# A change to a kernel

A Trainium2 kernel in Tile. Each change is traced through the code before it is run; then its result is given, and at the end why.

## The reference

~~~python
import numpy as np
import jax
import jax.numpy as jnp
def _softmax(x, axis=-1):
    return jax.nn.softmax(x, axis=axis)
def _gelu(x):
    return jax.nn.gelu(x, approximate=True)
def _silu(x):
    return jax.nn.silu(x)
def _sigmoid(x):
    return jax.nn.sigmoid(x)
def _layernorm(x, axis=-1, eps=1e-05):
    m = jnp.mean(x, axis=axis, keepdims=True)
    v = jnp.var(x, axis=axis, keepdims=True)
    return (x - m) / jnp.sqrt(v + eps)
def _scatter_add(tgt, idx, src, axis=0):
    return tgt.at[idx].add(src)
def _segment_sum(src, seg, n):
    return jax.ops.segment_sum(src, seg, n)
kernel_name = 'mk_gnn_preln_d2_gnn_r8_844b83'
def setup_inputs(seed: int=0):
    np.random.seed(seed)
    _w = jnp.asarray
    def _rec_inputs():
        import jax
        import jax.numpy as jnp
        _gk = jax.random.key(seed)
        x = -0.0002117 + 1 * jax.random.normal(jax.random.fold_in(_gk, 1), (6250, 512), jnp.float32)
        src = jax.random.randint(jax.random.fold_in(_gk, 2), (100000,), 0, 6250, jnp.int32)
        dst = jnp.minimum((6250 * jax.random.uniform(jax.random.fold_in(_gk, 3), (100000,)) ** 2.0).astype(jnp.int32), 49999)
        _o = jnp.argsort(dst, stable=True)
        src = src[_o]
        dst = dst[_o]
        edge_attr_8 = jax.random.uniform(jax.random.fold_in(_gk, 13), (100000, 8), jnp.float32, 0.0, 1)
        return (x, src, dst, edge_attr_8)
    x, src, dst, edge_attr_8 = _rec_inputs()
    def _L0_gnn_setup():
        import jax, jax.numpy as jnp
        import numpy as np
        N = 6250
        E = 100000
        IN_DIM = 512
        OUT_DIM = 64
        NUM_HEADS = 8
        NEG_SLOPE = 0.2
        key = jax.random.key(seed)
        ks = jax.random.split(key, 8)
        feat = jax.random.normal(ks[0], (N, IN_DIM), dtype=jnp.float32)
        dist = jax.random.uniform(ks[1], (E, NUM_HEADS), dtype=jnp.float32)
        src = jax.random.randint(ks[2], (E,), 0, N, dtype=jnp.int32)
        dst = jax.random.randint(ks[3], (E,), 0, N, dtype=jnp.int32)
        W = jax.random.normal(ks[4], (NUM_HEADS * OUT_DIM, IN_DIM), dtype=jnp.float32) / np.sqrt(IN_DIM)
        b = jax.random.normal(ks[5], (NUM_HEADS * OUT_DIM,), dtype=jnp.float32) * 0.01
        w_att_src = jax.random.normal(ks[6], (NUM_HEADS, OUT_DIM), dtype=jnp.float32)
        w_att_dst = jax.random.normal(ks[7], (NUM_HEADS, OUT_DIM), dtype=jnp.float32)
        return {'feat': feat, 'dist': dist, 'src': src, 'dst': dst, 'W': W, 'b': b, 'w_att_src': w_att_src, 'w_att_dst': w_att_dst}
    _L0_gnn_all = _L0_gnn_setup()
    _L0_gnn_in = {k: v for k, v in _L0_gnn_all.items() if k in ('W', 'b', 'w_att_src', 'w_att_dst')}
    del _L0_gnn_all
    def _L1_gnn_setup():
        import jax, jax.numpy as jnp
        import numpy as np
        N_NODES = 1250
        N_EDGES = 20000
        IN_DIM = 512
        OUT_DIM = 512
        LN_EPS = 1e-05
        key = jax.random.key(seed)
        k_x, k_src, k_ws, k_wn = jax.random.split(key, 4)
        x = jax.random.normal(k_x, (N_NODES, IN_DIM), dtype=jnp.float32)
        edge_src = jax.random.randint(k_src, (N_EDGES,), 0, N_NODES, dtype=jnp.int32)
        edge_dst = jnp.repeat(jnp.arange(N_NODES, dtype=jnp.int32), N_EDGES // N_NODES)
        deg = jnp.full((N_NODES,), float(N_EDGES // N_NODES), dtype=jnp.float32)
        scale = 1.0 / np.sqrt(IN_DIM)
        W_self = jax.random.normal(k_ws, (OUT_DIM, IN_DIM), dtype=jnp.float32) * scale
        W_neigh = jax.random.normal(k_wn, (OUT_DIM, IN_DIM), dtype=jnp.float32) * scale
        bias = jnp.zeros((OUT_DIM,), dtype=jnp.float32)
        gamma = jnp.ones((OUT_DIM,), dtype=jnp.float32)
        beta = jnp.zeros((OUT_DIM,), dtype=jnp.float32)
        return {'x': x, 'edge_src': edge_src, 'edge_dst': edge_dst, 'deg': deg, 'W_self': W_self, 'W_neigh': W_neigh, 'bias': bias, 'gamma': gamma, 'beta': beta}
    _L1_gnn_all = _L1_gnn_setup()
    _L1_gnn_in = {k: v for k, v in _L1_gnn_all.items() if k in ('W_self', 'W_neigh', 'bias', 'gamma', 'beta')}
    del _L1_gnn_all
    return {'x': x, 'src': src, 'dst': dst, 'edge_attr_8': edge_attr_8, 'L0_gnn_W': _L0_gnn_in['W'], 'L0_gnn_b': _L0_gnn_in['b'], 'L0_gnn_w_att_src': _L0_gnn_in['w_att_src'], 'L0_gnn_w_att_dst': _L0_gnn_in['w_att_dst'], 'L1_gnn_W_self': _L1_gnn_in['W_self'], 'L1_gnn_W_neigh': _L1_gnn_in['W_neigh'], 'L1_gnn_bias': _L1_gnn_in['bias'], 'L1_gnn_gamma': _L1_gnn_in['gamma'], 'L1_gnn_beta': _L1_gnn_in['beta']}
def reference(x, src, dst, edge_attr_8, L0_gnn_W, L0_gnn_b, L0_gnn_w_att_src, L0_gnn_w_att_dst, L1_gnn_W_self, L1_gnn_W_neigh, L1_gnn_bias, L1_gnn_gamma, L1_gnn_beta):
    import jax
    import jax.numpy as jnp
    def _L0_gnn_ref(feat, dist, src, dst, W, b, w_att_src, w_att_dst):
        import jax, jax.numpy as jnp
        import numpy as np
        N = 6250
        E = 100000
        IN_DIM = 512
        OUT_DIM = 64
        NUM_HEADS = 8
        NEG_SLOPE = 0.2
        h = jax.nn.leaky_relu(feat @ W.T + b, negative_slope=NEG_SLOPE)
        h = h.reshape(N, NUM_HEADS, OUT_DIM)
        e_src = jnp.sum(h * w_att_src, axis=-1)
        e_dst = jnp.sum(h * w_att_dst, axis=-1)
        e = jax.nn.leaky_relu(e_src[src] + e_dst[dst], negative_slope=NEG_SLOPE)
        m = jax.ops.segment_max(e, dst, num_segments=N)
        ex = jnp.exp(e - m[dst])
        s = jax.ops.segment_sum(ex, dst, num_segments=N)
        a = ex / s[dst] * dist
        msg = h[src] * a[:, :, None]
        out = jax.ops.segment_sum(msg, dst, num_segments=N)
        return out.reshape(N, NUM_HEADS * OUT_DIM)
    def _L1_gnn_ref(x, edge_src, edge_dst, deg, W_self, W_neigh, bias, gamma, beta):
        import jax, jax.numpy as jnp
        import numpy as np
        N_NODES = 1250
        N_EDGES = 20000
        IN_DIM = 512
        OUT_DIM = 512
        LN_EPS = 1e-05
        n = x.shape[0]
        h_self = jnp.einsum('nd,od->no', x, W_self)
        neigh_sum = jax.ops.segment_sum(x[edge_src], edge_dst, num_segments=n)
        neigh_mean = neigh_sum / jnp.maximum(deg, 1.0)[:, None]
        h_neigh = jnp.einsum('nd,od->no', neigh_mean, W_neigh)
        h = h_self + h_neigh + bias
        mu = jnp.mean(h, axis=-1, keepdims=True)
        var = jnp.mean(jnp.square(h - mu), axis=-1, keepdims=True)
        h = (h - mu) * jax.lax.rsqrt(var + LN_EPS)
        return h * gamma + beta
    deg = jnp.maximum(jax.ops.segment_sum(jnp.ones(dst.shape, jnp.float32), dst, num_segments=6250), 1.0)
    h = jnp.maximum(_layernorm(x, axis=-1), 0.0)
    x = x + _L0_gnn_ref(h, edge_attr_8, src, dst, L0_gnn_W, L0_gnn_b, L0_gnn_w_att_src, L0_gnn_w_att_dst)
    h = jnp.maximum(_layernorm(x, axis=-1), 0.0)
    x = x + _L1_gnn_ref(h, src, dst, deg, L1_gnn_W_self, L1_gnn_W_neigh, L1_gnn_bias, L1_gnn_gamma, L1_gnn_beta)
    return x
_drawn_inputs = setup_inputs
def setup_inputs(seed=0):
    import zlib
    import numpy as np
    out = dict(_drawn_inputs(seed))
    spreads = {'L1_gnn_bias': (0.0, 0.1), 'L1_gnn_gamma': (1.0, 0.2), 'L1_gnn_beta': (0.0, 0.1)}
    factors = {'L0_gnn_b': 8.0}
    for name, (base, spread) in spreads.items():
        noise = np.random.default_rng([zlib.crc32(name.encode()), seed]).standard_normal(out[name].shape)
        drawn = base * np.exp(spread * noise) if base else spread * noise
        out[name] = jnp.asarray(drawn.astype(out[name].dtype))
    for name, factor in factors.items():
        out[name] = (out[name] * factor).astype(out[name].dtype)
    return out
~~~

## The kernel

This version passes the check below. Parts that the changes do not touch are left out, as marked.

~~~python
from contextlib import ExitStack
import concourse.bass as bass
import concourse.tile as tile
from concourse import mybir
from concourse.bass import ds
from concourse._compat import with_exitstack
FT = mybir.dt.float32
FR = mybir.dt.float32r
I32 = mybir.dt.int32
AF = mybir.ActivationFunctionType
OP = mybir.AluOpType
AX = mybir.AxisListType
N, D, E, H = 6250, 512, 100000, 8
NT = 49
NP = 57 * 128
SPARE = 49
NQ = 4
NL = 196
ES = NL * 128
T = 3
NW = 66
# ... lines 22 to 30 left out
LATES = 7
# ... lines 32 to 39 left out
def gnn_kernel(ctx, tc, x, srcp, dstp, attrp, wt0, b0, wsrc, wdst, wts, wtn, bias1, gamma1, beta1, out):
    nc = tc.nc
    V, A, G, S, P = nc.vector, nc.scalar, nc.gpsimd, nc.sync, nc.tensor
    order = ExitStack()
    order.enter_context(tc.manual_schedule())
    def dram(name, shape, dt=FT):
        return nc.dram_tensor(name, shape, dt, kind="Internal").ap()
    h0_d = dram("h0_d", [NT * 128, RW])
    ed_d = dram("ed_d", [NT * 128, H])
# ... lines 49 to 51 left out
    h1_d = dram("h1_d", [NP, D])
    con = ctx.enter_context(tc.tile_pool(name="con", bufs=1))
    m_ = [0]
    ps = ctx.enter_context(tc.tile_pool(name="ps", bufs=1, space=bass.MemoryType.PSUM))
    def bank(tag, bufs=1):
        if tag == "m":
            m_[0] ^= 1
            tag, bufs = ("b", "f")[m_[0]], 1
        return ps.tile([128, 512], FT, name="ps_" + tag, tag=tag, bufs=bufs)
# ... lines 61 to 64 left out
    def step(gen):
        return next(gen, None)
    pro = ExitStack()
    wp = pro.enter_context(tc.tile_pool(name="wp", bufs=1))
    A.preload_act_table_set("natural_log_exp_and_others")
    jp = wp.tile([128, 128], I32, name="jp")
    G.iota(jp, pattern=[[1, 128]], base=0, channel_multiplier=-1)
# ... lines 72 to 74 left out
    G.iota(iota, pattern=[[1, 256]], base=0, channel_multiplier=0, allow_small_or_imprecise_dtypes=True)
# ... lines 76 to 82 left out
    V.tensor_reduce(diag[:, 0:H], ident[:, 0:NQ * H].rearrange("p (q c) -> p c q", q=NQ), axis=AX.X, op=OP.add)
    V.tensor_copy(diag[:, H:H + 1], diag[:, 0:1])
    qm = con.tile([128, NQ], FT, name="qm")
    V.tensor_reduce(qm, ident[:, 0:NQ * H].rearrange("p (q c) -> p q c", q=NQ), axis=AX.X, op=OP.add)
    rhsf = []
    for i in range(2):
        t_ = con.tile([128, H + 1], FT, name=f"rhsf{i}")
        V.tensor_copy(t_, diag)
        rhsf.append(t_)
    exs = []
    for i in range(2):
        t_ = con.tile([128, T, NQ, H + 1], FT, name=f"ex{i}")
        V.memset(t_, 1.0)
        exs.append(t_)
    edb = []
    for i in range(6):
        t_ = con.tile([128, NQ * H], FT, name=f"edb{i}")
        G.memset(t_, 0.0)
        edb.append(t_)
# ... lines 102 to 104 left out
    def pad_rows():
        zrow = wp.tile([128, D + 16], FT, name="zrow")
        G.memset(zrow, 0.0)
        a, n = divmod(NP - N, 128)
# ... lines 109 to 114 left out
    ones2 = con.tile([2, 128], FR, name="ones2")
    V.tensor_copy(ones2, ones[0:2, :])
    def load_rows(tmp, src, eng=A):
        b2 = tmp.tile([128, D], FT, name="tmp_b")[0:2]
        eng.dma_start(b2, bass.AP(tensor=src.tensor, offset=src.offset, ap=[[0, 2], [1, D]]))
        return b2
    def split_rows(keep, tmp, b2, name, eng=V):
        hi = tmp.tile([128, D], FR, name="tmp_hi")[0:2]
# ... lines 123 to 126 left out
        rows = keep.tile([2, D], FR, name=name + "_rows")
# ... lines 128 to 130 left out
    def load_weight(tmp, w, name, eng=A):
        raw = tmp.tile([128, 4, D], FT, name=name + "_raw", bufs=1)
# ... lines 133 to 135 left out
    def split_weight(keep, raw, name, engs=(V, V, V, V)):
        hi = keep.tile([128, 4, D], FR, name=name + "_whi")
        lo = keep.tile([128, 4, D], FR, name=name + "_wlo")
        for k in range(4):
            A.activation(hi[:, k], raw[:, k], AF.Copy)
            engs[k].tensor_tensor(out=lo[:, k], in0=raw[:, k], in1=hi[:, k].bitcast(FT), op=OP.subtract)
        return hi, lo
    def rstd_of(pool, var, width, name, dest=None, n=None):
        n = n or width
        v, y, t_ = (pool.tile([128, width], FT, name=name + "_" + c)[:, 0:n] for c in "vyt")
        V.tensor_scalar(v, var, EPS, None, op0=OP.add)
        yield
        A.activation(y, v, AF.Ln)
        A.activation(y, y, AF.Exp, scale=-0.5)
        yield
        V.tensor_tensor(out=t_, in0=y, in1=y, op=OP.mult)
        yield
        V.tensor_tensor(out=t_, in0=t_, in1=v, op=OP.mult)
        yield
        V.tensor_scalar(t_, t_, -0.5, 1.5, op0=OP.mult, op1=OP.add)
        yield
        dest = y if dest is None else dest
        V.tensor_tensor(out=dest, in0=y, in1=t_, op=OP.mult)
        yield
        return dest
    idx = con.tile([128, NQ, NL], I32, name="idx")
# ... lines 162 to 172 left out
    dpool = pro.enter_context(tc.tile_pool(name="dpool", bufs=2))
    tmp = pro.enter_context(tc.tile_pool(name="tmp", bufs=1))
# ... lines 175 to 179 left out
    def load_x(g):
        n, t0 = sizes[g], first[g]
        xg[g] = dpool.tile([128, 5, D], FT, name="xg", bufs=4)
# ... lines 183 to 189 left out
    for i, w in enumerate((wsrc, wdst)):
        S.dma_start(watt[:, i], bass.AP(tensor=w.tensor, offset=w.offset, ap=[[0, 128], [1, D]]))
    load_x(3)
    ip = pro.enter_context(tc.tile_pool(name="ip", bufs=1))
    bqi = ip.tile([128, 3], I32, name="bqi")
    S.dma_start(bqi, bass.AP(tensor=dstp.tensor, offset=dstp.offset + 1 + E // 4, ap=[[0, 128], [E // 4, 3]]),
# ... lines 196 to 208 left out
    def i_convert():
        A.activation(dnf, dn, AF.Copy)
        yield
        A.activation(dpf, dp, AF.Copy)
# ... lines 213 to 240 left out
    def i_load():
        for q in range(NQ):
            sreg[q] = 0 if q == 0 else S.value_load(sint[0:1, q:q + 1], min_val=0, max_val=E)
            for t_, src, o in ((sn, srcp, 0), (dnn, dstp, 1), (dpp, dstp, 0)):
                S.dma_start(t_[:, q], src[ds(sreg[q] + o, ES)].rearrange("(f p e) -> p f e", p=98, e=128))
# ... lines 246 to 262 left out
    def i_float():
        for a_, b_ in ((dnnf, dnn), (snf, sn), (dppf, dpp)):
            for q in range(0, NQ, 2):
                A.activation(a_[:, q:q + 2], b_[:, q:q + 2], AF.Copy)
                yield
    dstt = ip.tile([128, NQ, NL], FT, name="dstt")
    def i_turn(srcs, dest, f):
# ... lines 270 to 273 left out
        A.activation(dest[:, :, f * 98:f * 98 + 98], pv, AF.Copy)
        yield
    def i_pen():
        pen = ip.tile([98, NQ, 2, 128], FT, name="pen_n")
        G.tensor_tensor(out=pen, in0=dnnf, in1=dppf, op=OP.subtract)
        yield
        yield
        G.tensor_scalar(pen, pen, 0.0, -BIG, op0=OP.is_gt, op1=OP.mult)
# ... lines 282 to 313 left out
    def i_rel():
        w = NW - 1
        for q in range(NQ):
            p_, q2 = divmod(q, 2)
            G.tensor_tensor(out=dsr[:, 0:w, p_, :, q2], in0=dstt[:, q, 0:w * T].rearrange("p (w j) -> p w j", j=T),
                            in1=bbs[:, q, 0:w].unsqueeze(2).to_broadcast([128, w, T]), op=OP.subtract)
            G.tensor_tensor(out=dsr[:, w, p_, 0:1, q2], in0=dstt[:, q, w * T:w * T + 1], in1=bbs[:, q, w:w + 1],
                            op=OP.subtract)
            yield
    def i_shift():
        for q in range(NQ):
            p_, q2 = divmod(q, 2)
            r = slice(64 * q2, 64 * q2 + 64)
# ... lines 327 to 341 left out
    sl = {}
    def i_slot1():
        G.iota(sl_at, pattern=[[SB, 10], [1, SA_]], base=S0, channel_multiplier=0, allow_small_or_imprecise_dtypes=True)
        G.iota(spare, pattern=[[0, 16], [1, 8]], base=SPARE, channel_multiplier=0, allow_small_or_imprecise_dtypes=True)
# ... lines 346 to 369 left out
        V.tensor_reduce(km[:, 0:1], kc, axis=AX.X, op=OP.max)
# ... lines 371 to 373 left out
        V.tensor_scalar(late, pcol[0:R], float(NT), 1000.0, op0=OP.is_ge, op1=OP.mult)
# ... lines 375 to 377 left out
        sl.update(rk=rk, key=key, jk=jk)
        yield
        yield
    def i_slot2():
        p = bank("s")
        P.transpose(p[0:R, 0:R], sl["key"].to_broadcast([R, R]), ident[0:R, 0:R])
        yield
        pos = ip.tile([R, 1], FT, name="pos")
        V.tensor_scalar(sl["jk"][:, 0:R], p[0:R, 0:R], sl["key"], 0.0, op0=OP.is_lt, op1=OP.add, accum_out=pos)
# ... lines 387 to 391 left out
        P.matmul(p2[0:R, 0:2], pm, sl["rk"], start=True, stop=True)
# ... lines 393 to 397 left out
        sl.update(rs=rs, u=u)
        yield
        yield
    def i_slot3():
        p = bank("s")
        P.transpose(p[0:R, 0:R], sl["u"].to_broadcast([R, R]), ident[0:R, 0:R])
# ... lines 404 to 416 left out
        V.tensor_tensor(out=r50[:, 0:1], in0=sl["rs"][:, 0:1], in1=r50[:, 1:2], op=OP.subtract)
# ... lines 418 to 424 left out
        sl.update(tm=tm)
        yield
    def i_flag():
# ... lines 428 to 438 left out
        V.tensor_reduce(f[:, 1:2], wn.rearrange("p q w -> p (q w)"), axis=AX.X, op=OP.max)
# ... lines 440 to 442 left out
        V.tensor_reduce(f[:, 2:3], d4, axis=AX.X, op=OP.min)
# ... lines 444 to 450 left out
        V.tensor_reduce(f[:, 3:4], d4, axis=AX.X, op=OP.max)
        V.tensor_scalar(f[:, 3:4], f[:, 3:4], float(ES), None, op0=OP.is_gt)
        V.tensor_scalar(f[:, 4:5], sl["tm"][0:1, NT - 1:NT], float(NS), None, op0=OP.is_ge)
# ... lines 454 to 458 left out
        V.tensor_reduce(f[:, 5:6], br[:, :, 0:n], axis=AX.XY, op=OP.max)
        V.tensor_reduce(f[:, 6:7], f[:, 0:6], axis=AX.X, op=OP.max)
# ... lines 461 to 465 left out
    def tables():
# ... lines 467 to 472 left out
        for f in range(2):
            yield from i_turn(snf, idx, f)
# ... lines 475 to 478 left out
    def stats(t):
# ... lines 480 to 484 left out
        if by_act(t):
            junk = dpool.tile([128, D], FT, name="junk_a", bufs=1)
            A.activation(junk, xg[g][:, i], AF.Copy, scale=-1.0 / D, accum_out=av[:, i, 0:1])
            A.activation(junk, xg[g][:, i], AF.Square, bias=av[:, i, 0:1], accum_out=av[:, i, 1:2])
# ... lines 489 to 503 left out
    def product(pt, hi, lo, whi_, wlo_, last, stop=False):
        for k in range(4):
            for a_, w_ in ((hi, whi_), (hi, wlo_), (lo, whi_)):
                P.matmul(pt, a_[:, k], w_[:, k], start=not last[0], stop=stop and k == 3 and w_ is whi_ and a_ is lo)
                last[0] = True
    def norm(t):
        g, i = where[t]
        st["hn", t] = hn = dpool.tile([128, D], FT, name="hn")
        A.activation(hn, xg[g][:, i], AF.Identity, scale=rsg[g][:, i:i + 1], bias=nbg[g][:, i:i + 1])
    def turn(t):
# ... lines 514 to 517 left out
        hi = dpool.tile([128, 4, 128], FR, name="hi", bufs=4)
        A.activation(hi.rearrange("p k n -> p (k n)"), pt, AF.Relu)
        lo = dpool.tile([128, 4, 128], FR, name="lo", bufs=4)
# ... lines 521 to 523 left out
    def multiply(t):
        hi, lo = st.pop(("hl", t))
        pm = bank_w()
        last = [False]
        product(pm, hi, lo, whi, wlo, last)
        P.matmul(pm, ones2, brow0, start=False, stop=True)
        st["pm", t] = pm
    def mult(t):
        pm = st.pop(("pm", t))
        raw = dpool.tile([128, D], FT, name="raw")
        A.activation(raw, pm, AF.Copy)
        hr = dpool.tile([128, RW + H], FT, name="hr", bufs=5)
        V.scalar_tensor_tensor(hr[:, 0:D], raw, 0.2, raw, op0=OP.mult, op1=OP.max)
        pr = dpool.tile([128, 2, D], FT, name="pr", bufs=3)
        (G if t < NT - 2 else V).tensor_tensor(out=pr, in0=hr[:, None, 0:D].to_broadcast([128, 2, D]), in1=watt, op=OP.mult)
        st["pr", t] = (pr, hr)
    def heads(t):
        pr, hr = st.pop(("pr", t))
        V.tensor_reduce(hr[:, D:RW + H], pr.rearrange("p a (h d) -> p (a h) d", d=64), axis=AX.X, op=OP.add)
        S.dma_start(h0_d[t * 128:(t + 1) * 128, :], hr[:, 0:RW])
        S.dma_start(ed_d[t * 128:(t + 1) * 128, :], hr[:, RW:RW + H])
    def run(gen):
        for _ in gen:
            pass
# ... lines 548 to 556 left out
    brow0 = split_rows(wp, tmp, b0_2, "b0", G)
# ... lines 558 to 576 left out
    for t in range(NT):
        if t + 3 < NT:
# ... lines 579 to 582 left out
        if t + 2 < NT:
            turn(t + 2)
        fill(3)
        if 2 <= t < NT:
            heads(t - 2)
        fill(3)
        if 0 < t < NT:
            multiply(t)
            mult(t)
            if t >= NT - 2:
                heads(t)
        for _ in range(3 if t == 0 else 2):
            if seen < min(NT, t + LEAD) and where[seen][0] in xg:
# ... lines 596 to 598 left out
        if t > 5:
            step(pads)
        if 1 <= t < NT - 3:
            step(tb)
        if t % 2 and 30 <= t < NT - 3:
            step(tb)
# ... lines 605 to 614 left out
    kp = ctx.enter_context(tc.tile_pool(name="kp", bufs=1))
    keep = kp.tile([128, LATES + 1, D], FT, name="keep")
    lay0 = ExitStack()
    gp = lay0.enter_context(tc.tile_pool(name="gp", bufs=1))
    penb = [gp.tile([NQ * H, T * 128 + 1], FT, name=f"penb{i}") for i in range(4)]
    gbuf = gp.tile([128, NB, NQ, T, RW], FT, name="gbuf")
    lp = lay0.enter_context(tc.tile_pool(name="lp", bufs=2))
    GT, ES_, OHs, OHTs, PEN, AT, ZP, E_, PB, ET, MF, MR, NX, EX, AA, WS, WC, CS, FP, FD, RS, F9, SA, AP_ = ({} for _ in range(24))
    breg = {}
    def njof(k):
        return T if k < NW - 1 else 1
# ... lines 626 to 630 left out
    def gather(k):
        GT[k] = g_ = gbuf[:, k % NB]
        tiles = [(q, j) for q, j in TILES if j < njof(k)]
        if k >= NW - 3:
            tiles.sort(key=lambda t: t[1])
        for q, j in tiles:
            c = k * T + j
            G.indirect_dma_start(out=g_[:, q, j, :], out_offset=None, in_=h0_d,
                                 in_offset=bass.IndirectOffsetOnAxis(ap=idx[:, q, c:c + 1], axis=0))
    def attr_turn(k, h):
        c, kk = divmod(k, CH)
# ... lines 642 to 645 left out
                AT[c] = lp.tile([128, H, NQ * CH * T], FT, name="at")
# ... lines 647 to 653 left out
    def attr_copy(k, h):
        if h in AP_:
            pv = AP_.pop(h)
            A.activation(AT[k // CH + 1][:, h:h + 4, 0:pv.shape[2]], pv, AF.Copy)
    def ed_tile(k, p):
        return edb[k // GRP[1] % 3 if p == 0 else 3 + k % 3]
    def load_edges(k):
        n = njof(k) * 128
        for p in (1, 0):
# ... lines 663 to 665 left out
            for q2 in range(2):
                S.dma_start(eb[64 * q2:64 * q2 + 64, (2 * p + q2) * H:(2 * p + q2 + 1) * H], ed_d[ds(base(k, 2 * p + q2), M), :])
        PEN[k] = pn = penb[k % 4]
        S.dma_start(pn[:, 0:n + 1], pen_d[:, k * T * 128:k * T * 128 + n + 1])
    def onehot(k, bufs=5):
        nj = njof(k)
        OHs[k] = oh = lp.tile([128, 2, T, 2, M], FT, name="oh", bufs=bufs)
# ... lines 673 to 681 left out
    def carry_sel(k, dt=FT):
# ... lines 683 to 685 left out
    def front_turn(k, p):
# ... lines 687 to 689 left out
        for j in range(njof(k)):
            P.transpose(pt[:, j * 128:j * 128 + 128], OHs[k][:, p, j].rearrange("e b n -> e (b n)"), ident)
    def front_copy(k, p):
        n = njof(k) * 128
        A.activation(OHTs[k][:, p, 0:n], FP.pop((k, p))[:, 0:n], AF.Copy)
    def front_dst(k):
        n = njof(k) * 128
# ... lines 697 to 700 left out
    def parts(k, i):
        return range(0, min(LA, njof(k))) if i == 0 else range(LA, njof(k))
# ... lines 703 to 707 left out
    def soft_pick(k, i):
        js = parts(k, i)
        if js:
            ES_[k, i] = es = lp.tile([128, (LA, T - LA)[i], NQ * H], FT, name=f"es{i}")
            A.activation(es[:, 0:len(js)].rearrange("p j (q h) -> p j q h", q=NQ),
                         GT[k][:, :, js[0]:js[-1] + 1, D:RW].rearrange("p q j h -> p j q h"), AF.Copy)
    def soft_copy(k):
        n = njof(k) * 128
        E_[k] = e = lp.tile([NQ * H, T * 128], FT, name="e")
        A.activation(e[:, 0:n], ZP[k][0:NQ * H, 0:n], AF.Copy)
    def max_before(k):
        n = njof(k) * 128
# ... lines 720 to 722 left out
    def max_ahead(k):
        n = min(LA, njof(k)) * 128
        NX[k] = nx = lp.tile([NQ * H, LA * 128], FT, name="nx", bufs=1)
        V.tensor_tensor_scan(nx[:, n - 1::-1], PEN[k][:, n:0:-1], ZP[k][0:NQ * H, n - 1::-1], ms[0:NQ * H], op0=OP.add,
                             op1=OP.max)
    def max_all(k):
        n = njof(k) * 128
# ... lines 730 to 734 left out
    def soft_turn(k, i):
# ... lines 736 to 739 left out
        for j in range(njof(k)):
            P.transpose(pb[:, i, j], src[:, j * 128:j * 128 + 128], ident[0:NQ * H, 0:NQ * H])
    def soft_back(k):
        ET[k] = t_ = lp.tile([128, 2, T * NQ * H], FT, name="et")
        w = njof(k) * NQ * H
        A.activation(t_[:, :, 0:w], PB[k][:, 0:2 * T * NQ * H].rearrange("p (i w) -> p i w", i=2)[:, :, 0:w], AF.Copy)
        E_.pop(k)
    def leaky(k):
        w = njof(k) * NQ * H
        t_ = ET[k][:, :, 0:w]
        pb = PB.pop(k)[:, 0:2 * T * NQ * H].rearrange("p (i w) -> p i w", i=2)[:, :, 0:w]
        V.scalar_tensor_tensor(t_, pb, 0.2, t_, op0=OP.mult, op1=OP.max)
    def soft_sub(k):
        e, m = (ET[k][:, i, 0:njof(k) * NQ * H] for i in range(2))
        V.tensor_tensor(out=e, in0=e, in1=m, op=OP.subtract)
    def soft_exp(k):
        nj = njof(k)
        EX[k] = ex = exs[k % 2]
        e = ET.pop(k)[:, 0].rearrange("p (j q h) -> p j q h", j=T, q=NQ)
        A.activation(ex[:, 0:nj, :, 0:H], e[:, 0:nj], AF.Exp)
    def weigh(k):
        nj = njof(k)
        AA[k] = aa = c_aa[:, k % 2 * 96:k % 2 * 96 + 96].rearrange("p (j q h) -> p j q h", j=T, q=NQ)
        c, kk = divmod(k, CH)
        nt = min(CH * T, NL - c * CH * T)
        at = AT[c][:, :, 0:NQ * nt].rearrange("p h (q t) -> p t q h", q=NQ)
# ... lines 766 to 777 left out
    def fac_exp(k):
        A.activation(FD[k][:, 3:4], FD[k][:, 2:3], AF.Exp)
    def fac_rows(k):
        RS[k] = rs = lp.tile([NQ * H, 256], FT, name="rsel", bufs=1)
# ... lines 782 to 797 left out
    def rescale(k):
        f9 = F9.pop(k)
        WC[k] = wc = lp.tile([128, 2, AW], FT, name="wc", bufs=1)
# ... lines 801 to 807 left out
    def message(k, p, i):
        if i < njof(k) - (njof(k) == T and not (p and k in IDLE)):
            eng = G if p and i and k in IDLE else V
            q = slice(2 * p, 2 * p + 2)
            x4 = GT[k][:, q, i, 0:D].rearrange("p b (h d) -> p b h d", h=H)
            eng.tensor_tensor(out=x4, in0=x4, in1=(AA if eng is V else A2)[k][:, i, q].unsqueeze(3).to_broadcast([128, 2, H, D // H]),
                              op=OP.mult)
    def message_part(k):
        if njof(k) == T:
            x3 = GT[k][:, 0, T - 1, 0:D // 2].rearrange("p (h d) -> p h d", d=D // H)
            V.tensor_tensor(out=x3, in0=x3, in1=AA[k][:, T - 1, 0, 0:H // 2].unsqueeze(2).to_broadcast([128, H // 2, D // H]),
                            op=OP.mult)
    def message_act(k, p, i):
        if njof(k) == T and p and k in IDLE:
            if i == 0:
                message(k, p, T - 1)
        elif njof(k) == T:
            q2, h0 = divmod(4 * i, H)
            for h in range(h0, h0 + 4):
                x_ = GT[k][:, 2 * p + q2, T - 1, h * 64:h * 64 + 64]
                A.activation(x_, x_, AF.Copy, scale=A2[k][:, T - 1, 2 * p + q2, h:h + 1])
    def add_up(k, p, j):
        if j >= njof(k):
            return
        oh, ex, g_ = OHs[k], EX[k], GT[k]
# ... lines 833 to 837 left out
        for q2 in range(2):
            r = slice(64 * q2, 64 * q2 + 64)
            P.matmul(w[r, :], oh[:, p, j, q2], g_[:, 2 * p + q2, j, 0:D], start=(j == 0), stop=False, skip_group_check=True)
        for q2 in range(2):
            r = slice(64 * q2, 64 * q2 + 64)
            P.matmul(sv[r, p], oh[:, p, j, q2], ex[:, j, 2 * p + q2], start=(j == 0 and p == 0), stop=False,
                     skip_group_check=True)
    def finish(k, p):
# ... lines 846 to 851 left out
        if p:
            GT.pop(k)
    def evac(k, p):
# ... lines 855 to 857 left out
        A.activation(WS[k][:, p, 0:D], w, AF.Copy)
        if p:
            A.activation(WS[k][:, :, D:AW], sv, AF.Copy)
# ... lines 861 to 864 left out
    def store(k, p, acc, width):
        for q2 in range(2):
            q = 2 * p + q2
            if k % GRP[q] == GRP[q] - 1 or k == NW - 1:
                i_ = S.dma_start(acc[ds(base(k, q), M), :], WS[k][64 * q2:64 * q2 + 64, p, 0:width])
# ... lines 870 to 883 left out
    def slot_load(s, r=None):
# ... lines 885 to 888 left out
        sx = lp.tile([128, D], FT, name="sx", bufs=3) if s + 1 != LATE[0] else keep[:, LATES]
        S.dma_start(sx, x[ds(r, 128), :])
        SA[s] = (r, sa, sx)
    def residual(s, sa, sx, engs=(V, V)):
# ... lines 893 to 899 left out
        engs[1].tensor_tensor(out=sx, in0=sx, in1=sa[:, 0:D], op=OP.add)
        yield
    def slot_run(s, engs=(V, V)):
        r, sa, sx = SA.pop(s)
# ... lines 904 to 907 left out
        yield from residual(s, sa, sx, engs)
        s6 = lp.tile([128, 6], FT, name="s6_0")
        V.bn_stats(s6, sx)
# ... lines 911 to 917 left out
        A.activation(sx, sx, AF.Relu, scale=y, bias=slc[:, s, 10:11])
        if s + 1 == LATE[0]:
            DONE.append((r, sx))
        else:
            S.dma_start(h1_d[ds(r, 128), :], sx)
# ... lines 923 to 926 left out
    """.split()]
# ... lines 928 to 931 left out
    def when(k, f, *a):
        if 0 <= k < NW:
            f(k, *a)
# ... lines 935 to 945 left out
    LATE = list(range(NS - LATES, NS))
    STEPS = dict(
        FT0=(4, front_turn, 0), FT0c=(4, front_copy, 0), FT1=(3, front_turn, 1), FT1c=(3, front_copy, 1),
        FD=(3, front_dst), ECa=(3, soft_pick, 0), SSa=(3, soft_src, 0), ECb=(2, soft_pick, 1), SSb=(2, soft_src, 1), EZ=(2, soft_copy), SCF=(2, max_before), NX=(2, max_ahead),
# ... lines 950 to 955 left out
        A00=(0, add_up, 0, 0), A01=(0, add_up, 0, 1), A02=(0, add_up, 0, 2),
        A10=(0, add_up, 1, 0), A11=(0, add_up, 1, 1), A12=(0, add_up, 1, 2), C0=(0, finish, 0), C1=(0, finish, 1),
        EV0=(0, evac0), EV1=(-1, evac1), OH=(4, onehot), CS=(0, later(carry_sel)))
    STEPS.update({f"H{p}{i}": (0, message_act, p, i) for p in range(2) for i in range(4) if p or i})
    ORDER = """
    FT1 D1a S S S D0a S D0b H10 A00 CS H11 TE H02 EV1 NX S H01 SCR S D0c A01 RESC TM H03 ECb AT0 FL FT1c SSb OH A10 A02
    S FDf D1b H12 FX RH L CM LM EZ H13 SUB C0 EXP AT0c RS AT1 PF SCF A11 AT1c FT0 S S S F9a A12 FD F9b ECa S SSa S EV0
    FT0c AA S C1
    """.split()
    def late_x(i):
        ROW[LATE[i]] = r = S.value_load(tab[0:1, LATE[i]:LATE[i] + 1], min_val=0, max_val=NP - 128)
        S.dma_start(keep[:, i], x[ds(r, 128), :])
    last = none()
    ROW = {}
    for k in range(-4, NW + 1):
        sl_ = slot_run(slot(k - 3)) if slot(k - 3) is not None and slot(k - 3) not in LATE else none()
        c, kk = divmod(k, CH)
        when(k + 4, load_edges)
# ... lines 974 to 977 left out
        for name in ORDER:
            if name[0:2] == "AT":
                (attr_copy if name[3:] else attr_turn)(k, 4 * int(name[2]))
            elif name == "S":
                step(sl_)
            elif name == "L":
                step(last)
            else:
                d, f, *a = STEPS[name]
                when(k + d, f, *a)
# ... lines 988 to 990 left out
        last = sl_
        if k >= -1:
            when(k + NB, gather)
    late_sa = gbuf[:, (NW - 4) % NB].rearrange("p q j r -> p (q j r)")[:, 0:LATES * AW].rearrange("p (i c) -> p i c", c=AW)
    for i, s_ in enumerate(LATE):
        S.dma_start(late_sa[:, i], acc0_d[ds(ROW[s_], 128), :])
    run(last)
    for r, hs in DONE:
        S.dma_start(h1_d[ds(r, 128), :], hs)
    DONE.clear()
    lmv = lp.tile([128, LATES, 2], FT, name="lmv", bufs=1)
    LHALF = (range(0, 4), range(4, LATES))
    def late_part(i):
        return slc[:, LATE[i[0]]:LATE[i[-1]] + 1]
    def late_ones(i):
        c = late_part(i)[:, :, 0:H + 1]
        V.tensor_scalar(c, late_sa[:, i[0]:i[-1] + 1, D:AW], 1.0, None, op0=OP.max)
        V.reciprocal(c, c)
    def late_mult(i):
        sa = late_sa[:, i]
        if i % 3 == 2:
            for h in range(H):
                c = slice(h * 64, h * 64 + 64)
                A.activation(sa[:, c], sa[:, c], AF.Copy, scale=slc[:, LATE[i], h:h + 1])
        else:
            step(residual(LATE[i], sa, keep[:, i], (G, G)))
    def late_add(i):
        (V if i in (0, 1, 3, 6) else G).tensor_tensor(out=keep[:, i], in0=keep[:, i], in1=late_sa[:, i, 0:D], op=OP.add)
    def late_stats(i):
        s6 = lp.tile([128, 6], FT, name="s6_0")
        V.bn_stats(s6, keep[:, i])
        V.bn_aggr(lmv[:, i], s6)
    def late_scales(i):
        c, mv = late_part(i), lmv[:, i[0]:i[-1] + 1]
        yield from rstd_of(lp, mv[:, :, 1], LATES, "lt", c[:, :, 9], n=len(i))
        V.scalar_tensor_tensor(c[:, :, 10], mv[:, :, 0], -1.0, c[:, :, 9], op0=OP.mult, op1=OP.mult)
    def late_relu(i):
        sa, c = late_sa[:, i], slc[:, LATE[i]]
        A.activation(sa[:, 0:D], keep[:, i], AF.Relu, scale=c[:, 9:10], bias=c[:, 10:11])
        apart(S.dma_start(h1_d[ds(ROW[LATE[i]], 128), :], sa[:, 0:D]), LATE[i], late0)
    one, two = LHALF
    late_ones(one)
    for i in (0, 1, 3, 2):
        late_mult(i)
    late_ones(two)
    late_mult(5)
    late_add(0)
    late_stats(0)
    late_add(1)
    late_mult(4)
    late_add(2)
    late_stats(1)
    late_add(3)
    late_mult(6)
    late_stats(3)
    late_stats(2)
    a = late_scales(one)
    step(a)
    step(a)
    late_add(4)
    late_add(5)
    late_add(6)
    step(a)
    step(a)
    late_stats(4)
    run(a)
    for i in one:
        late_relu(i)
    late_stats(6)
    late_stats(5)
    run(late_scales(two))
# ... lines 1062 to 1078 stand in the diff
        raws = [load_weight(tmp, w, n_, S) for w, n_ in ((wts, "ws1"), (wtn, "wn1"))]
        b1_2 = load_rows(tmp, bias1, S)
# ... lines 1081 to 1088 stand in the diff
    lp = lay1.enter_context(tc.tile_pool(name="lp1", bufs=2))
    WS.clear()
    HL = {}
    s_ = [0]
    def bank_s():
        s_[0] = (s_[0] + 1) % 3
        return bank("s") if s_[0] == 0 else bank("w", 2)
    def add_up1(k, p, j):
        if j >= njof(k):
            return
        if j == 0:
            BK[p] = bank_s()
        for q2 in range(2):
            P.matmul(BK[p][64 * q2:64 * q2 + 64, :], OHs[k][:, p, j, q2], GT[k, p][:, q2, j, :], start=(j == 0),
                     stop=False, skip_group_check=True)
    def finish1(k, p):
        w = BK.pop(p)
        if k:
            for part in HL.pop((k - 1, p)):
                P.matmul(w, CS[k][:, p], part, start=False, stop=True, skip_group_check=True)
        BK[k, p] = w
        GT.pop((k, p))
        if p:
            OHs.pop(k)
            CS.pop(k, None)
    def evac1_(k, p):
        if p == 0:
            WS[k] = lp.tile([128, 2, D], FT, name="ws")
        A.activation(WS[k][:, p], BK.pop((k, p)), AF.Copy)
        store(k, p, acc1_d, D)
        if p:
            WS.pop(k - 2, None)
    def carry_split(k, p):
        hi = lp.tile([128, D], FR, name=f"chi{p}", bufs=1)
        lo = lp.tile([128, D], FR, name=f"clo{p}", bufs=1)
        V.tensor_copy(hi, WS[k][:, p])
        V.tensor_tensor(out=lo, in0=WS[k][:, p], in1=hi.bitcast(FT), op=OP.subtract)
        HL[k, p] = (hi, lo)
    def slot1_load(s, r=None):
        if r is None:
            r = S.value_load(tab[0:1, s:s + 1], min_val=0, max_val=NP - 128)
        s0 = lp.tile([128, D], FT, name="s0_1")
        S.dma_start(s0, acc0_d[ds(r, 128), 0:D])
        sx = lp.tile([128, D], FT, name="sx1", bufs=4)
        S.dma_start(sx, x[ds(r, 128), :])
        SA[s] = (r, s0, sx)
    OWN = {}
    def own_load(s):
        r = S.value_load(tab[0:1, s:s + 1], min_val=0, max_val=NP - 128)
        hs = lp.tile([128, D], FT, name="hs")
        S.dma_start(hs, h1_d[ds(r, 128), :])
        SA[s] = (r, hs)
    def own_place(s):
        n = s - LATE[0]
        return own1[:, n] if n >= 0 else keep[:, LATES] if n == -1 else attrs[:, (n + 3) * D:(n + 4) * D]
    def own_run(s):
        r, hs = SA.pop(s)
        pt = turn_on(hs, "t")
        yield
        yield
        hi, lo = parts_of(0)
        halves(pt, hi, lo)
        yield
        pm = bank("m", 2)
        product(pm, hi, lo, wsh, wsl, [False])
        P.matmul(pm, ones2, rows1, start=False, stop=True)
        yield
        yield
        OWN[s] = own = own_place(s)
        A.activation(own, pm, AF.Copy)
        yield
    def parts_of(i):
        return [lp.tile([128, 4, 128], FR, name=f"{n_}{i}", bufs=1) for n_ in ("hi", "lo")]
# ... lines 1162 to 1166 left out
    def halves(pt, hi, lo):
        A.activation(hi.rearrange("p k n -> p (k n)"), pt, AF.Copy)
        V.tensor_tensor(out=lo.rearrange("p k n -> p (k n)"), in0=pt, in1=hi.rearrange("p k n -> p (k n)").bitcast(FT),
                        op=OP.subtract)
    def slot1_pre(s):
        r, s0, sx = SA.pop(s)
        yield from residual(s, s0, sx)
        if s in OWN:
            SA[s] = (r, None, sx)
            yield
            return
        hs = lp.tile([128, D], FT, name="hs")
        A.activation(hs, sx, AF.Relu, scale=slc[:, s, 9:10], bias=slc[:, s, 10:11])
        SA[s] = (r, hs, sx)
        yield
    def slot1_sums(s):
        r, hs, sx = SA.pop(s)
        sa = lp.tile([128, D], FT, name="sa")
        S.dma_start(sa, acc1_d[ds(r, 128), :])
        SA[s] = (r, hs, sx, sa)
    def slot1_mean(s):
        sa = SA[s][3]
        if s not in OWN:
            A.activation(sa, sa, AF.Copy, scale=slc[:, s, 8:9])
    def slot1_run(s):
        r, hs, sx, sa = SA.pop(s)
        pts, parts = [], []
        for src, tag in ((hs, "t"), (sa, "z")):
            if src is not None:
                pts.append(turn_on(src, tag))
            yield
        for i, pt in enumerate(pts):
            parts.append(parts_of(i))
            halves(pt, *parts[-1])
        yield
        pm = bank("m", 2)
        last = [False]
        if s not in OWN:
            product(pm, *parts[0], wsh, wsl, last)
        yield
        product(pm, *parts[-1], wnh, wnl, last, s in OWN)
        if s not in OWN:
            P.matmul(pm, ones2, rows1, start=False, stop=True)
        yield
        if s in OWN:
            o = lp.tile([128, D], FT, name="o1")
            V.scalar_tensor_tensor(o, pm, slc[:, s, 8:9], OWN[s], op0=OP.mult, op1=OP.add)
            pm = o
        s6 = lp.tile([128, 6], FT, name="s6_1")
        V.bn_stats(s6, pm)
        yield
        mv = lp.tile([128, 2], FT, name="mv_1")
        V.bn_aggr(mv, s6)
        yield
        y = yield from rstd_of(lp, mv[:, 1:2], 1, "s1")
        nb = lp.tile([128, 1], FT, name="nb1")
        V.scalar_tensor_tensor(nb, mv[:, 0:1], -1.0, y, op0=OP.mult, op1=OP.mult)
        yield
        o = pm if s in OWN else lp.tile([128, D], FT, name="o1")
        A.activation(o, pm, AF.Identity, scale=y, bias=nb)
        eng = G if LATE[0] - 2 <= s < LATE[0] else V
        eng.tensor_tensor(out=sx, in0=sx, in1=gb[:, 1], op=OP.add)
        yield
        eng.tensor_tensor(out=o, in0=o, in1=gb[:, 0], op=OP.mult)
        eng.tensor_tensor(out=o, in0=o, in1=sx, op=OP.add)
        DONE.append((r, o))
        yield
    def put_out():
        for r, o in DONE:
            S.dma_start(out[ds(r, 128), :], o)
# ... lines 1237 to 1252 stand in the diff
        G.tensor_tensor(out=LT[i]["sx"], in0=LT[i]["sx"], in1=gb[:, 1], op=OP.add)
    def late_turn(i):
        v = LT[i]
        v["hi"], v["lo"] = parts_of(i % 2)
        v["pt"] = pt = bank("tz"[i % 2])
        for k in range(4):
            P.transpose(pt[:, k * 128:k * 128 + 128], v["y"][:, k * 128:k * 128 + 128], ident)
        A.activation(v["hi"].rearrange("p k n -> p (k n)"), pt, AF.Copy)
    def late_low(i):
        v = LT[i]
        V.tensor_tensor(out=v["lo"].rearrange("p k n -> p (k n)"), in0=v["pt"],
                        in1=v["hi"].rearrange("p k n -> p (k n)").bitcast(FT), op=OP.subtract)
    def late_product(i):
        v = LT[i]
        v["pm"] = bank("w", 2)
        product(v["pm"], v["hi"], v["lo"], wnh, wnl, [False], True)
    def late_stats(i):
        if not 0 <= i < NLATE:
            return
        v = LT[i]
        V.scalar_tensor_tensor(v["y"], v["pm"], slc[:, v["s"], 8:9], OWN[v["s"]], op0=OP.mult, op1=OP.add)
        yield True
        s6 = small.tile([128, 6], FT, name="s6_1")
        V.bn_stats(s6, v["y"])
        yield True
        v["mv"] = mv = small.tile([128, 2], FT, name="mv_1")
        V.bn_aggr(mv, s6)
        v["rs"] = small.tile([128, 1], FT, name="rs1")
        v["gen"] = rstd_of(small, mv[:, 1:2], 1, "s1", v["rs"])
        yield True
        step(v["gen"])
        yield True
    def late_root(i):
        step(LT[i]["gen"])
    def late_newton(i):
        if not 0 <= i < NLATE:
            return
        v = LT[i]
        for _ in v["gen"]:
            yield True
        nb = small.tile([128, 1], FT, name="nb1")
        V.scalar_tensor_tensor(nb, v["mv"][:, 0:1], -1.0, v["rs"], op0=OP.mult, op1=OP.mult)
        v["nb"] = nb
        yield True
    def late_norm(i):
        v = LT[i]
        A.activation(v["y"], v["y"], AF.Identity, scale=v["rs"], bias=v["nb"])
    def late_end(i):
        v = LT.pop(i)
        (V if i == NLATE - 1 else G).tensor_tensor(out=v["y"], in0=v["y"], in1=gb[:, 0], op=OP.mult)
        (V if i > 2 else G).tensor_tensor(out=v["y"], in0=v["y"], in1=v["sx"], op=OP.add)
        apart(S.dma_start(out[ds(v["r"], 128), :], v["y"]), v["s"], late1)
    def late(f, i):
        if 0 <= i < NLATE:
            f(i)
    breg.clear()
    for k in range(5):
        for q in range(NQ):
            base(k, q)
    def at(w, f):
        if slot(w) is not None:
            return f(slot(w))
        return none()
    free = [k for k in range(1, NW) if slot(k - 2) is None]
# ... lines 1317 to 1322 stand in the diff
            own_load(own_at[k + 1])
# ... lines 1324 to 1363 stand in the diff
    carry_split(k - 1, 0)
    evac1_(k - 1, 1)
    early(k - 1, slot1_sums)
    early(k - 2, slot1_mean)
    carry_split(k - 1, 1)
    for p in range(2):
        for j in range(T):
            add_up1(k, p, j)
        finish1(k, p)
        evac1_(k, p)
    for i in range(NLATE):
        late_sums(i)
    step(sl_)
    step(last)
    step(sl_)
    step(last)
    step(sl_)
    run(ends)
    put_out()
    step(last)
    step(sl_)
    step(sl_)
    for i in range(NLATE):
        late_beta(i)
    for i in range(-1, NLATE + 4):
        late(late_turn, i + 1)
        late(late_norm, i - 4)
        late(late_low, i + 1)
        late(late_product, i)
        late(late_root, i - 2)
        if i < 1:
            for _ in range(2 if i < 0 else 9):
                step(last)
        if i < 2:
            for _ in range(0 if i < 0 else 9 if i < 1 else 9):
                step(sl_)
        if i == 1:
            put_out()
        a, b = late_stats(i - 1), late_newton(i - 3)
        while step(a) or step(b):
            step(b)
        late(late_end, i - 4)
    lay1.close()
    order.close()
    lp = ctx.enter_context(tc.tile_pool(name="lp2", bufs=2))
    fv = nc.values_load(flag[0:1, 0:1], min_val=0, max_val=1)
    with tc.If(fv > 0):
        NE = -(-E // 128)
        mx_d = dram("mx_d", [NT * 128, H])
        rows = lp.tile([128, AW], FT, name="grow", bufs=1)
        V.memset(rows, 0.0)
        low = lp.tile([128, H], FT, name="glow", bufs=1)
        V.memset(low, -BIG)
        with tc.For_i(0, NT * 128, 128) as r:
            S.dma_start(acc0_d[ds(r, 128), :], rows)
            S.dma_start(acc1_d[ds(r, 128), :], rows[:, 0:D])
            S.dma_start(mx_d[ds(r, 128), :], low)
        def fetch(dest, table, ix):
            G.indirect_dma_start(out=dest, out_offset=None, in_=table,
                                 in_offset=bass.IndirectOffsetOnAxis(ap=ix, axis=0))
        def put(table, ix, src):
            G.indirect_dma_start(out=table, out_offset=bass.IndirectOffsetOnAxis(ap=ix, axis=0), in_=src, in_offset=None)
        def ends(r):
            ix = lp.tile([128, 2], I32, name="gix")
            S.dma_start(ix[:, 0:1], srcp[ds(r, 128)].rearrange("(p o) -> p o", o=1), allow_slow_non_contiguous=True)
            S.dma_start(ix[:, 1:2], dstp[ds(r + 1, 128)].rearrange("(p o) -> p o", o=1), allow_slow_non_contiguous=True)
            V.tensor_scalar(ix[:, 1:2], ix[:, 1:2], NT * 128 - 1, None, op0=OP.min)
            df = lp.tile([128, 1], FT, name="gdf")
            V.tensor_copy(df, ix[:, 1:2])
            pt = bank("t")
# ... lines 1434 to 1456 left out
        with tc.For_i(0, NE * 128, 128) as r:
            ix, eq = ends(r)
# ... lines 1459 to 1463 left out
            for h in range(H):
# ... lines 1465 to 1467 left out
                V.tensor_reduce(mh[:, h:h + 1], et, axis=AX.X, op=OP.max)
# ... lines 1469 to 1472 left out
        with tc.For_i(0, NE * 128, 128) as r:
            ix, eq = ends(r)
# ... lines 1475 to 1479 left out
            A.activation(ms_[:, D:D + H], e, AF.Exp)
# ... lines 1481 to 1488 left out
        with tc.For_i(0, NT * 128, 128) as r:
            slot_load(NS, r)
            run(slot_run(NS))
        with tc.For_i(0, NE * 128, 128) as r:
            ix, eq = ends(r)
            hg = lp.tile([128, D], FT, name="ghh")
            fetch(hg, h1_d, ix[:, 0:1])
            add_rows(acc1_d, ix, eq, hg, D)
        with tc.For_i(0, NT * 128, 128) as r:
            slot_load(NS, r)
            run(slot_run(NS))
            slot1_load(NS, r)
            run(slot1_pre(NS))
            slot1_sums(NS)
            slot1_mean(NS)
            run(slot1_run(NS))
            put_out()
_INS = ["x", "srcp", "dstp", "attrp", "wt0", "b0", "wsrc", "wdst", "wts", "wtn", "bias1", "gamma1", "beta1"]
def layout(x, src, dst, edge_attr_8, L0_gnn_W, L0_gnn_b, L0_gnn_w_att_src, L0_gnn_w_att_dst, L1_gnn_W_self,
# ... lines 1508 to 1511 left out
    return dict(
# ... lines 1513 to 1531 left out
~~~

## The check

Each version is built for the chip and then run in the instruction-level simulator with its race detector on. The run must end, and the outputs must be finite and agree with the reference within bounds. A version can fail by a data race, a semaphore race, a deadlock, NaN or inf, wrong values, a read of memory that it has not written, or a refusal by the build. The simulator fills memory that was never written with NaN and refuses most reads of bytes that still belong to an earlier tile. Tile gives a tile its slot at its first write; tiles of one tag take their slots in the order in which the code first writes them, while other ready work may be reordered; a deadlock over slots is found when the kernel is built. The race detector takes semaphore waits and drains, with what follows from them, as order. Queue order serves between TensorE's matmuls and transposes, except in the row-tile case below; on another engine it does not order a compute instruction's write after an earlier compute instruction's read, whatever the distance. It also counts as data races, when nothing orders them, two engines on one PSUM bank and 32-partition quadrant, reads included; two matmuls from different row tiles of one tiling mode into one bank and quadrant; and two Pool instructions in which different Q7 cores both read or both write the same 16 partitions, the cores being counted from each operand's start partition. A wait on an engine's compute instruction covers its earlier compute instructions. Most reads of SBUF or PSUM bytes last written under another tensor's name are refused, padding included.

## Change 1, to the kernel above

~~~diff
--- before.py
+++ after.py
@@ -1062,17 +1062,16 @@
     for i in two:
         late_relu(i)
     lay0.close()
-    def gather1(k):
-        for p in range(2):
-            GT[k, p] = g_ = g1.tile([128, 2, T, D], FT, name="g")
-            for j in range(njof(k)):
-                for q2 in range(2):
-                    c = k * T + j
-                    G.indirect_dma_start(out=g_[:, q2, j, :], out_offset=None, in_=h1_d[0:NT * 128, :],
-                                         in_offset=bass.IndirectOffsetOnAxis(ap=idx[:, 2 * p + q2, c:c + 1], axis=0))
+    def gather1(k, p):
+        GT[k, p] = g_ = ring[:, (2 * k + p) % 5]
+        for j in range(njof(k)):
+            for q2 in (1, 0):
+                c = k * T + j
+                G.indirect_dma_start(out=g_[:, q2, j, :], out_offset=None, in_=h1_d[0:NT * 128, :],
+                                     in_offset=bass.IndirectOffsetOnAxis(ap=idx[:, 2 * p + q2, c:c + 1], axis=0))
     lay1 = ExitStack()
     wp1 = ctx.enter_context(tc.tile_pool(name="wp1", bufs=1))
-    g1 = lay1.enter_context(tc.tile_pool(name="gp1", bufs=5))
+    ring = lay1.enter_context(tc.tile_pool(name="gp1", bufs=1)).tile([128, 5, 2, T, D], FT, name="g")
     own1 = wp1.tile([128, LATES, D], FT, name="own1")
     small = lay1.enter_context(tc.tile_pool(name="small1", bufs=5))
     with tc.tile_pool(name="raw1", bufs=1) as tmp:
@@ -1081,8 +1080,8 @@
         gb = wp1.tile([128, 2, D], FT, name="gb")
         for i, v in enumerate((gamma1, beta1)):
             S.dma_start(gb[:, i], bass.AP(tensor=v.tensor, offset=v.offset, ap=[[0, 128], [1, D]]))
-        for k in range(3):
-            gather1(k)
+        for n in range(5):
+            gather1(*divmod(n, 2))
         wsh, wsl = split_weight(wp1, raws[0], "ws1")
         wnh, wnl = split_weight(wp1, raws[1], "wn1")
         rows1 = split_rows(wp1, tmp, b1_2, "b1")
@@ -1237,16 +1236,11 @@
         DONE.clear()
     NLATE = len(LATE)
     LT = {}
-    PIECES = []
-    def piece():
-        if not PIECES:
-            t_ = g1.tile([128, 2, T, D], FT, name="g")
-            PIECES.extend(t_[:, j // T, j % T] for j in range(2 * T))
-        return PIECES.pop(0)
+    PIECES = [ring[:, (2 * NW + i // (2 * T)) % 5, i % (2 * T) // T, i % T] for i in range(NLATE)]
     def late_sums(i):
         s = LATE[i]
         r = S.value_load(tab[0:1, s:s + 1], min_val=0, max_val=NP - 128)
-        y, sx = piece(), keep[:, i]
+        y, sx = PIECES[i], keep[:, i]
         S.dma_start(y, acc1_d[ds(r, 128), :])
         LT[i] = dict(s=s, r=r, y=y, sx=sx)
     def late_beta(i):
@@ -1317,6 +1311,13 @@
     own_at = dict(zip(free, [*LATE, *range(NS - LATES - 3, NS - LATES)]))
     def early(w, f):
         return at(w, f) if slot(w) not in LATE else none()
+    STEPS1 = dict(EV0=(-1, evac1_, 0), CS0=(-1, carry_split, 0), EV1=(-1, evac1_, 1), CS1=(-1, carry_split, 1), OH=(1, onehot, 3),
+                  SEL=(1, carry_sel, FR), C0=(0, finish1, 0), C1=(0, finish1, 1), G0=(3, gather1, 0), G1=(2, gather1, 1))
+    STEPS1.update({f"A{p}{j}": (0, add_up1, p, j) for p in range(2) for j in range(T)})
+    SLOTS1 = dict(MEAN=(-2, slot1_mean), SUMS=(-1, slot1_sums))
+    ORDER1 = """
+    EV0 MEAN sl A00 en CS0 la en A01 en OH en la en A02 G1 en C0 sl PUT EV1 SUMS A10 CS1 SEL A11 A12 G0 sl PRE C1 la
+    """.split()
     last, ends = none(), none()
     for k in range(-1, NW - 1):
         if k + 1 in own_at:
@@ -1324,40 +1325,25 @@
         early(k, slot1_load)
         sl_ = own_run(own_at[k]) if k in own_at else early(k - 2, slot1_run)
         pre = early(k, slot1_pre)
-        when(k - 1, evac1_, 0)
-        early(k - 2, slot1_mean)
-        step(sl_)
-        when(k, add_up1, 0, 0)
-        step(ends)
-        when(k - 1, carry_split, 0)
-        step(last)
-        step(ends)
-        when(k, add_up1, 0, 1)
-        step(ends)
-        when(k + 1, onehot, 3)
-        step(ends)
-        step(last)
-        step(ends)
-        when(k, add_up1, 0, 2)
-        step(ends)
-        when(k, finish1, 0)
-        step(sl_)
-        run(ends)
-        put_out()
-        when(k - 1, evac1_, 1)
-        early(k - 1, slot1_sums)
-        when(k, add_up1, 1, 0)
-        when(k - 1, carry_split, 1)
-        when(k + 1, carry_sel, FR)
-        when(k, add_up1, 1, 1)
-        when(k, add_up1, 1, 2)
-        step(sl_)
-        run(pre)
-        when(k, finish1, 1)
-        step(last)
+        for name in ORDER1:
+            if name == "sl":
+                step(sl_)
+            elif name == "la":
+                step(last)
+            elif name == "en":
+                step(ends)
+            elif name == "PUT":
+                run(ends)
+                put_out()
+            elif name == "PRE":
+                run(pre)
+            elif name in SLOTS1:
+                d, f = SLOTS1[name]
+                early(k + d, f)
+            elif k >= 0 or name[0] != "G":
+                d, f, *a = STEPS1[name]
+                when(k + d, f, *a)
         last, ends = sl_, last
-        if k >= 0:
-            when(k + 3, gather1)
     k = NW - 1
     sl_ = early(k - 2, slot1_run)
     evac1_(k - 1, 0)
~~~

### Trace

1. Hunks in order.
 - `gather1(k, p)` now fills one half, `ring[:, (2 * k + p) % 5]`, with `q2` taken as 1 then 0.
 - Pool `gp1` goes from tag "g" with five buffers to one tile `ring` [128, 5, 2, T, D].
 - The prologue issues five gathers instead of three pairs.
 - `PIECES` becomes a fixed list of seven [128, D] views of `ring`; `piece()` goes.
 - `STEPS1`, `SLOTS1` and `ORDER1` are new tables.
 - The loop body becomes a dispatcher over those names; the gather at the end of a trip becomes `G1` after `A02` and `G0` after `A12`.
 No PSUM tag and no `lp` tag is altered.

2. Space and shape. Each old buffer held 2·3·512·4 = 12288 bytes per partition, and five make 61440. The new tile is 5·12288 = 61440 bytes with one buffer. The pool stands at the same place in the order of opening. A slice of `ring` has shape [128, 2, 3, 512], so `g_[:, q2, j, :]` is still a contiguous [128, 512] destination and `GT[k, p][:, q2, j, :]` the same moving operand. Space and shape are unchanged.

3. Does every pair (k, p) get gathered exactly once, before its reader? Prologue: n = 0..4 through `divmod(n, 2)` gives (0,0), (0,1), (1,0), (1,1), (2,0). Trip -1: `elif k >= 0 or name[0] != "G"` skips G0 and G1, which would have repeated (2,0) and (1,1). Trip 0: G1 gives (2,1), G0 gives (3,0). Trip 1: (3,1), (4,0). Trip 62: (64,1), (65,0). Trip 63: (65,1); G0 asks for 66 and `0 <= k < NW` drops it. Trip 64 asks for 66 and 67, both dropped. That is n = 0..131 without gap or repeat, and each at least two trips ahead of its readers.

4. Without the pool's release mechanism, can a gather land in a slot whose old rows are still to be read later in the code? G1 in trip k is n = 2k+5, slot 2k mod 5, which belongs to (k,0). Its readers are `A00`, `A01`, `A02`, all earlier in `ORDER1`; `C0` reads `HL` and `CS`, not `GT`. G0 is n = 2k+6, slot of (k,1), read by `A10`, `A11`, `A12`, again all earlier. Numbers for k = 0: G1 fills slot 0, after slot 0's three `j` are multiplied; G0 fills slot 1 after `A12`. For k = 30: G1 is n = 65, slot 0, and (30,0) is n = 60, slot 0. For k = 62: G0 is n = 130, slot 0, and (62,1) is n = 125, slot 0. The code order is write after last read every time. Had G1 stood before `A02`, the values would have been wrong; it does not.

5. Is that order enforced between Pool-issued DMA and TensorE? Queue order cannot do it, since the engines are independent processors synchronised only by semaphores, as the Trainium skill's architecture overview says. The framework records read-after-write and write-after-read on tile accesses and generates the semaphores. `ring` is one tile, so both accesses fall in one history, on equal bytes. The first layer relies on the same form with `GT[k] = g_ = gbuf[:, k % NB]`. The matmul of (k+2,1) likewise gets its wait on that gather's DMA, and reversing `q2` changes only which one is issued first: `idx[:, 2 * p + q2, c:c + 1]` and `g_[:, q2, j, :]` still use the same `q2`. The ordering question closes on these recorded accesses.

6. Waits removed with the old blocks: the slot waits of tag "g", in particular the sixth prologue tile, which needed (0,0) released by trip 0. The replacement is the write-after-read of step 4. Could it deadlock? A G1 gather waits for `A02` of its own trip, which needs `onehot(k)` from trip k-1 and gathers from earlier trips. The waits on `ring` inside the loop point backwards in the code, and no slot of `ring` is ever requested again. No cycle can form from these waits alone.

7. Partial fill: for k = 65, `njof` is 1, so only j = 0 of slots 0 and 1 is written. `add_up1` returns at `if j >= njof(k)`, so stale j = 1, 2 rows are not read.

8. `PIECES`: 2·NW = 132, 132 mod 5 = 2. Items 0..5 are slot 2 at (0,0)..(1,2); item 6 is slot 133 mod 5 = 3 at (0,0). Slot 2 last held n = 127, that is (63,1); slot 3 held n = 128, that is (64,0). Both were read inside the loop, before `late_sums`. The tail's trip 65 reads slots 0 and 1 only. Each piece is written by `S.dma_start(y, acc1_d[ds(r, 128), :])` before `late_turn` transposes it, under the name of `ring`. The seven views are disjoint, so `late_stats` writing `v["y"]` touches no neighbour.

9. Dispatcher against the old body, in order: EV0, MEAN (-2), sl, A00, en, CS0, la, en, A01, en, OH, en, la, en, A02, en, C0, sl, PUT, EV1, SUMS (-1), A10, CS1, SEL, A11, A12, sl, PRE, C1, la. The sequence matches the old lines one for one, G1 and G0 apart. Offsets: evac and carry_split -1, onehot +1 with 3, carry_sel +1 with `FR`. A name starting with G other than G0/G1 does not occur, so the guard hides nothing else. `PUT` does `run(ends)` then `put_out()` as before.

10. First write of `ring`: the tile must wait for every earlier tile under its 61440 bytes, including any part of `gbuf` still feeding `late_relu` stores. Those are earlier in the code, and the gathers read `h1_d`, which those stores fill, so this only delays. The body of `apart` is left out; its calls are unaltered and the gathers read the same range of `h1_d`.

11. Weighing. No fault was found. The riskiest access is G1's overwrite of the slot of (k,0) in the same trip; it is closed by `A02 G1` in `ORDER1` together with the recorded write-after-read on `ring`. A pass is forecast, with a small remainder for the unprinted dependency helpers.

Verdict before the run: it passes the check (chance of passing: 92 in 100).

### Result

The version passed the check.

## Why change 1 passed

A near version gave wrong values:

~~~text
output 0 (6250, 512): relative error 7.162e-02 (under 2e-2 is asked for); farthest at (1509, 111): 1.9276067018508911 for -0.9867293834686279
~~~

From that version to this one:

~~~diff
--- before.py
+++ after.py
@@ -1063,12 +1063,11 @@
         late_relu(i)
     lay0.close()
-    def gather1(k):
-        for p in range(2):
-            GT[k, p] = g_ = ring[:, (2 * k + p) % 5]
-            for j in range(njof(k)):
-                for q2 in (1, 0):
-                    c = k * T + j
-                    G.indirect_dma_start(out=g_[:, q2, j, :], out_offset=None, in_=h1_d[0:NT * 128, :],
-                                         in_offset=bass.IndirectOffsetOnAxis(ap=idx[:, 2 * p + q2, c:c + 1], axis=0))
+    def gather1(k, p):
+        GT[k, p] = g_ = ring[:, (2 * k + p) % 5]
+        for j in range(njof(k)):
+            for q2 in (1, 0):
+                c = k * T + j
+                G.indirect_dma_start(out=g_[:, q2, j, :], out_offset=None, in_=h1_d[0:NT * 128, :],
+                                     in_offset=bass.IndirectOffsetOnAxis(ap=idx[:, 2 * p + q2, c:c + 1], axis=0))
     lay1 = ExitStack()
     wp1 = ctx.enter_context(tc.tile_pool(name="wp1", bufs=1))
@@ -1082,6 +1081,6 @@
         for i, v in enumerate((gamma1, beta1)):
             S.dma_start(gb[:, i], bass.AP(tensor=v.tensor, offset=v.offset, ap=[[0, 128], [1, D]]))
-        for k in range(3):
-            gather1(k)
+        for n in range(5):
+            gather1(*divmod(n, 2))
         wsh, wsl = split_weight(wp1, raws[0], "ws1")
         wnh, wnl = split_weight(wp1, raws[1], "wn1")
@@ -1314,9 +1313,9 @@
         return at(w, f) if slot(w) not in LATE else none()
     STEPS1 = dict(EV0=(-1, evac1_, 0), CS0=(-1, carry_split, 0), EV1=(-1, evac1_, 1), CS1=(-1, carry_split, 1), OH=(1, onehot, 3),
-                  SEL=(1, carry_sel, FR), C0=(0, finish1, 0), C1=(0, finish1, 1))
+                  SEL=(1, carry_sel, FR), C0=(0, finish1, 0), C1=(0, finish1, 1), G0=(3, gather1, 0), G1=(2, gather1, 1))
     STEPS1.update({f"A{p}{j}": (0, add_up1, p, j) for p in range(2) for j in range(T)})
     SLOTS1 = dict(MEAN=(-2, slot1_mean), SUMS=(-1, slot1_sums))
     ORDER1 = """
-    EV0 MEAN sl A00 en CS0 la en A01 en OH en la en A02 en C0 sl PUT EV1 SUMS A10 CS1 SEL A11 A12 sl PRE C1 la
+    EV0 MEAN sl A00 en CS0 la en A01 en OH en la en A02 G1 en C0 sl PUT EV1 SUMS A10 CS1 SEL A11 A12 G0 sl PRE C1 la
     """.split()
     last, ends = none(), none()
@@ -1342,10 +1341,8 @@
                 d, f = SLOTS1[name]
                 early(k + d, f)
-            else:
+            elif k >= 0 or name[0] != "G":
                 d, f, *a = STEPS1[name]
                 when(k + d, f, *a)
         last, ends = sl_, last
-        if k >= 0:
-            when(k + 3, gather1)
     k = NW - 1
     sl_ = early(k - 2, slot1_run)
~~~

The easiest place to break is the ring of five slots for the 132 half-gathers n = 2k + p: a view such as `ring[:, (2 * k + p) % 5]` makes no request for a slot, so nothing delays a gather that stands before the last read of its slot's earlier rows. The framework orders conflicting accesses as the code writes them.

Here every write comes after that read. `A02 G1` fills n = 2k+5, the slot of (k,0), after `A00`, `A01` and `A02`; `A12 G0` fills n = 2k+6, the slot of (k,1), after `A12`. The prologue stops at `for n in range(5)`.

The near version gathered both halves together. Its prologue `for k in range(3)` also issued n = 5, slot 0, over (0,0). Its `when(k + 3, gather1)` at the end of trip k issued n = 2k+7, the slot of n = 2k+2, which is (k+1,0), first multiplied one trip later. So (k,0) read rows of (k+2,1) for k from 0 to 63 (at k = 63 only j = 0 was replaced). The rows were written, under the same name and ordered, hence no race or NaN, only the message's relative error 7.162e-02. Which elements suffered is not traced. The deciding rule comes from the code and the language's dependency tracking. Before the change, five buffers of tag "g" made the sixth tile wait for a release.

On a chip. No chip run of this version is shown, and a pass in the simulator leaves that open.

The trace in hindsight. The forecast was right. Step 4 decided it: G1 overwrites the slot of (k,0) and G0 that of (k,1), each after the last multiply. Recounted, n = 65 and n = 60 share slot 0, as do n = 130 and n = 125. Step 3's guard and step 8's slots 2 and 3 also recount. Step 6 saw that the sixth prologue gather depended on a release, which is what the near version lost. 

The result settles for the simulator the doubt of step 5 about recorded accesses and that of step 6 about deadlock. Step 10 partly rested on the left-out body of `apart`.

To carry over. When a pool of rotating tiles becomes one tile indexed modulo its slots, check for the prologue and for each trip that every write into a slot stands in the code after the last read of that slot's earlier contents, since no release delays it any more.
